# Broadcasting the hot ids across partitions with selector matmuls instead of broadcast DMAs and ScalarE copies, with the second copy held in the hidden-layer PSUM banks

A Trainium2 kernel in raw Bass, reviewed for correctness before it was run.

## The reference

~~~python
import numpy as np
import jax
import jax.numpy as jnp
def _softmax(x, axis=-1):
    return jax.nn.softmax(x, axis=axis)
def _gelu(x):
    return jax.nn.gelu(x, approximate=True)
def _silu(x):
    return jax.nn.silu(x)
def _sigmoid(x):
    return jax.nn.sigmoid(x)
def _layernorm(x, axis=-1, eps=1e-05):
    m = jnp.mean(x, axis=axis, keepdims=True)
    v = jnp.var(x, axis=axis, keepdims=True)
    return (x - m) / jnp.sqrt(v + eps)
def _scatter_add(tgt, idx, src, axis=0):
    return tgt.at[idx].add(src)
def _segment_sum(src, seg, n):
    return jax.ops.segment_sum(src, seg, n)
kernel_name = 'mk_dlrm_tower_d1_rec_r8_2349a2'
def setup_inputs(seed: int=0):
    np.random.seed(seed)
    _w = jnp.asarray
    def _rec_inputs():
        import jax
        import jax.numpy as jnp
        _tk = jax.random.key(seed)
        ids = jnp.stack([jax.random.randint(jax.random.fold_in(_tk, 200 + f), (512,), 0, v, jnp.int32) for f, v in enumerate([125000, 12500, 1250, 1250, 12500, 1000, 1000, 1000, 1250, 12500, 12500, 1250, 12500, 12500, 1250, 12500, 1000, 1250, 12500, 1000, 1250, 1250, 1250, 1250, 1000, 1250])], axis=1)
        tbl_0 = 0.05 * jax.random.normal(jax.random.fold_in(_tk, 500 + 0), (125000, 128), jnp.float32)
        tbl_1 = 0.05 * jax.random.normal(jax.random.fold_in(_tk, 500 + 1), (12500, 128), jnp.float32)
        tbl_2 = 0.05 * jax.random.normal(jax.random.fold_in(_tk, 500 + 2), (1250, 128), jnp.float32)
        tbl_3 = 0.05 * jax.random.normal(jax.random.fold_in(_tk, 500 + 3), (1250, 128), jnp.float32)
        tbl_4 = 0.05 * jax.random.normal(jax.random.fold_in(_tk, 500 + 4), (12500, 128), jnp.float32)
        tbl_5 = 0.05 * jax.random.normal(jax.random.fold_in(_tk, 500 + 5), (1000, 128), jnp.float32)
        tbl_6 = 0.05 * jax.random.normal(jax.random.fold_in(_tk, 500 + 6), (1000, 128), jnp.float32)
        tbl_7 = 0.05 * jax.random.normal(jax.random.fold_in(_tk, 500 + 7), (1000, 128), jnp.float32)
        tbl_8 = 0.05 * jax.random.normal(jax.random.fold_in(_tk, 500 + 8), (1250, 128), jnp.float32)
        tbl_9 = 0.05 * jax.random.normal(jax.random.fold_in(_tk, 500 + 9), (12500, 128), jnp.float32)
        tbl_10 = 0.05 * jax.random.normal(jax.random.fold_in(_tk, 500 + 10), (12500, 128), jnp.float32)
        tbl_11 = 0.05 * jax.random.normal(jax.random.fold_in(_tk, 500 + 11), (1250, 128), jnp.float32)
        tbl_12 = 0.05 * jax.random.normal(jax.random.fold_in(_tk, 500 + 12), (12500, 128), jnp.float32)
        tbl_13 = 0.05 * jax.random.normal(jax.random.fold_in(_tk, 500 + 13), (12500, 128), jnp.float32)
        tbl_14 = 0.05 * jax.random.normal(jax.random.fold_in(_tk, 500 + 14), (1250, 128), jnp.float32)
        tbl_15 = 0.05 * jax.random.normal(jax.random.fold_in(_tk, 500 + 15), (12500, 128), jnp.float32)
        tbl_16 = 0.05 * jax.random.normal(jax.random.fold_in(_tk, 500 + 16), (1000, 128), jnp.float32)
        tbl_17 = 0.05 * jax.random.normal(jax.random.fold_in(_tk, 500 + 17), (1250, 128), jnp.float32)
        tbl_18 = 0.05 * jax.random.normal(jax.random.fold_in(_tk, 500 + 18), (12500, 128), jnp.float32)
        tbl_19 = 0.05 * jax.random.normal(jax.random.fold_in(_tk, 500 + 19), (1000, 128), jnp.float32)
        tbl_20 = 0.05 * jax.random.normal(jax.random.fold_in(_tk, 500 + 20), (1250, 128), jnp.float32)
        tbl_21 = 0.05 * jax.random.normal(jax.random.fold_in(_tk, 500 + 21), (1250, 128), jnp.float32)
        tbl_22 = 0.05 * jax.random.normal(jax.random.fold_in(_tk, 500 + 22), (1250, 128), jnp.float32)
        tbl_23 = 0.05 * jax.random.normal(jax.random.fold_in(_tk, 500 + 23), (1250, 128), jnp.float32)
        tbl_24 = 0.05 * jax.random.normal(jax.random.fold_in(_tk, 500 + 24), (1000, 128), jnp.float32)
        tbl_25 = 0.05 * jax.random.normal(jax.random.fold_in(_tk, 500 + 25), (1250, 128), jnp.float32)
        _rk = jax.random.fold_in(_tk, 7)
        r_dense_features = -0.000520686 + 1.00062 * jax.random.normal(jax.random.fold_in(_rk, 101), (512, 128), jnp.float32)
        W_top1 = 0.0405887 * jax.random.normal(jax.random.fold_in(_tk, 801), (607, 512), jnp.float32)
        W_top2 = 0.0441942 * jax.random.normal(jax.random.fold_in(_tk, 802), (512, 256), jnp.float32)
        W_top3 = 0.0625 * jax.random.normal(jax.random.fold_in(_tk, 803), (256, 1), jnp.float32)
        b_top1 = jnp.zeros((512,), jnp.float32)
        b_top2 = jnp.zeros((256,), jnp.float32)
        return (r_dense_features, ids, tbl_0, tbl_1, tbl_2, tbl_3, tbl_4, tbl_5, tbl_6, tbl_7, tbl_8, tbl_9, tbl_10, tbl_11, tbl_12, tbl_13, tbl_14, tbl_15, tbl_16, tbl_17, tbl_18, tbl_19, tbl_20, tbl_21, tbl_22, tbl_23, tbl_24, tbl_25, W_top1, b_top1, W_top2, b_top2, W_top3)
    r_dense_features, ids, tbl_0, tbl_1, tbl_2, tbl_3, tbl_4, tbl_5, tbl_6, tbl_7, tbl_8, tbl_9, tbl_10, tbl_11, tbl_12, tbl_13, tbl_14, tbl_15, tbl_16, tbl_17, tbl_18, tbl_19, tbl_20, tbl_21, tbl_22, tbl_23, tbl_24, tbl_25, W_top1, b_top1, W_top2, b_top2, W_top3 = _rec_inputs()
    def _L0_rec_setup():
        import jax, jax.numpy as jnp
        import numpy as np
        B, F, D = (2048, 26, 128)
        key = jax.random.key(seed)
        k1, k2 = jax.random.split(key)
        dense_features = jax.random.normal(k1, (B, D), dtype=jnp.float32)
        sparse_values = jax.random.normal(k2, (B, F, D), dtype=jnp.float32)
        return {'dense_features': dense_features, 'sparse_values': sparse_values}
    _L0_rec_all = _L0_rec_setup()
    _L0_rec_in = {k: v for k, v in _L0_rec_all.items() if k in ()}
    del _L0_rec_all
    return {'r_dense_features': r_dense_features, 'ids': ids, 'tbl_0': tbl_0, 'tbl_1': tbl_1, 'tbl_2': tbl_2, 'tbl_3': tbl_3, 'tbl_4': tbl_4, 'tbl_5': tbl_5, 'tbl_6': tbl_6, 'tbl_7': tbl_7, 'tbl_8': tbl_8, 'tbl_9': tbl_9, 'tbl_10': tbl_10, 'tbl_11': tbl_11, 'tbl_12': tbl_12, 'tbl_13': tbl_13, 'tbl_14': tbl_14, 'tbl_15': tbl_15, 'tbl_16': tbl_16, 'tbl_17': tbl_17, 'tbl_18': tbl_18, 'tbl_19': tbl_19, 'tbl_20': tbl_20, 'tbl_21': tbl_21, 'tbl_22': tbl_22, 'tbl_23': tbl_23, 'tbl_24': tbl_24, 'tbl_25': tbl_25, 'W_top1': W_top1, 'b_top1': b_top1, 'W_top2': W_top2, 'b_top2': b_top2, 'W_top3': W_top3}
def reference(r_dense_features, ids, tbl_0, tbl_1, tbl_2, tbl_3, tbl_4, tbl_5, tbl_6, tbl_7, tbl_8, tbl_9, tbl_10, tbl_11, tbl_12, tbl_13, tbl_14, tbl_15, tbl_16, tbl_17, tbl_18, tbl_19, tbl_20, tbl_21, tbl_22, tbl_23, tbl_24, tbl_25, W_top1, b_top1, W_top2, b_top2, W_top3):
    import jax
    import jax.numpy as jnp
    def _L0_rec_ref(dense_features, sparse_values):
        import jax, jax.numpy as jnp
        import numpy as np
        B, F, D = (2048, 26, 128)
        sd = jnp.einsum('bfd,bd->bf', sparse_values, dense_features)
        ss = jnp.einsum('bfd,bgd->bfg', sparse_values, sparse_values)
        iu, ju = jnp.triu_indices(F, k=1)
        pairs = ss[:, iu, ju]
        return jnp.concatenate([dense_features, sd, pairs], axis=1)
    e = jnp.stack([tbl_0[ids[:, 0]], tbl_1[ids[:, 1]], tbl_2[ids[:, 2]], tbl_3[ids[:, 3]], tbl_4[ids[:, 4]], tbl_5[ids[:, 5]], tbl_6[ids[:, 6]], tbl_7[ids[:, 7]], tbl_8[ids[:, 8]], tbl_9[ids[:, 9]], tbl_10[ids[:, 10]], tbl_11[ids[:, 11]], tbl_12[ids[:, 12]], tbl_13[ids[:, 13]], tbl_14[ids[:, 14]], tbl_15[ids[:, 15]], tbl_16[ids[:, 16]], tbl_17[ids[:, 17]], tbl_18[ids[:, 18]], tbl_19[ids[:, 19]], tbl_20[ids[:, 20]], tbl_21[ids[:, 21]], tbl_22[ids[:, 22]], tbl_23[ids[:, 23]], tbl_24[ids[:, 24]], tbl_25[ids[:, 25]]], axis=1)
    z = _L0_rec_ref(r_dense_features, e)
    z = z.reshape(z.shape[0], -1)
    h = jnp.concatenate([z, r_dense_features], axis=1)
    h = jnp.maximum(h @ W_top1 + b_top1, 0.0)
    h = jnp.maximum(h @ W_top2 + b_top2, 0.0)
    y = h @ W_top3
    return y
_drawn_inputs = setup_inputs
def setup_inputs(seed=0):
    import zlib
    import numpy as np
    out = dict(_drawn_inputs(seed))
    spreads = {'b_top1': (0.0, 0.1), 'b_top2': (0.0, 0.1)}
    factors = {}
    for name, (base, spread) in spreads.items():
        noise = np.random.default_rng([zlib.crc32(name.encode()), seed]).standard_normal(out[name].shape)
        drawn = base * np.exp(spread * noise) if base else spread * noise
        out[name] = jnp.asarray(drawn.astype(out[name].dtype))
    for name, factor in factors.items():
        out[name] = (out[name] * factor).astype(out[name].dtype)
    return out
~~~

## The kernel before

This version passed the check below.

~~~python
from contextlib import ExitStack
import concourse.bass as bass
from concourse import mybir
F32 = mybir.dt.float32
F32R = mybir.dt.float32r
I32 = mybir.dt.int32
ALU = mybir.AluOpType
ACT = mybir.ActivationFunctionType
P = 128
BATCH, D, FIELDS = 512, 128, 26
H1, H2 = 512, 256
TILES = BATCH // P
SLOTS = FIELDS + 1
PITCH = 32
QUADS = P // PITCH
STEPS = -(-FIELDS // QUADS)
OC1, OC2 = H1 // P, H2 // P
HOT_ROWS = 1000
HOT = [5, 6, 7, 16, 19]
NHOT = len(HOT)
KT = 8
KP = HOT_ROWS // KT
KP_A = KP // 16 * 16
KS_ACT = [[4, 5, 6] if i % 2 == 0 else [4, 5] for i in range(NHOT)]
RUNS_DVE = [[(0, 2), (2, 4), (7, 8)] if i % 2 == 0 else [(0, 2), (2, 4), (6, 8)] for i in range(NHOT)]
RING = 3
EARLY = 1 + NHOT
SLOT_TABLES = HOT + [f for f in range(FIELDS) if f not in HOT]
COLD = SLOT_TABLES[NHOT:]
BATCHES, _slot = [], EARLY
while _slot < SLOTS:
    _end = min(SLOTS, 1 + QUADS * (-(-_slot // QUADS)))
    BATCHES.append((_slot, _end - _slot))
    _slot = _end
NB = len(BATCHES)
NB_DVE, NB_ACT = len(BATCHES[0::2]), len(BATCHES[1::2])
COLS = QUADS * FIELDS
PARTS = 4
BANKS = 2
PER_BANK = P // QUADS // PARTS // BANKS
BANK = 512
FOLD_DVE, FOLD_ACT = [0, 1], [2, 3]
def build(nc, ins, out):
    with ExitStack() as ctx:
        def sb(name, shape, dt=F32):
            return ctx.enter_context(nc.sbuf_tensor(name, shape, dt))
        def ps(name, shape):
            return ctx.enter_context(nc.psum_tensor(name, shape, F32))
        def sem(name):
            return ctx.enter_context(nc.semaphore(name))
        ids = sb("ids_sb", [P, TILES, FIELDS], I32)
        dense = sb("dense", [P, TILES, D])
        ident = sb("ident", [P, P])
        rows = sb("rows", [P, len(COLD), D])
        early = sb("early", [P, EARLY, BATCH])
        vecs = sb("vecs", [P, P, PITCH])
        dots = sb("dots", [P, STEPS, P])
        w1_dense = sb("w1_dense", [P, 2, H1])
        w1_fold = sb("w1_fold", [P, H1])
        w1_dots = sb("w1_dots", [P, STEPS, H1])
        w2 = sb("w2", [P, OC1, H2])
        w3 = sb("w3", [P, OC2])
        b1 = sb("b1", [P, OC1])
        b2 = sb("b2", [P, OC2])
        h1 = sb("h1", [P, OC1, P])
        h2 = sb("h2", [P, OC2, P])
        y = sb("y", [P, TILES])
        hot_ids = sb("hot_ids", [P, NHOT, BATCH], I32)
        table = sb("table", [P, NHOT, KT, D])
        table_hi = sb("table_hi", [P, NHOT, KT, D], F32R)
        table_lo = sb("table_lo", [P, NHOT, KT, D], F32R)
        row_id = sb("row_id", [P, KT])
        minus_row_id = sb("minus_row_id", [P, KT])
        distance = sb("distance", [P, 3, BATCH])
        one_hot = sb("one_hot", [P, RING, KT, BATCH], F32R)
        ps_dve = ps("ps_dve", [P, 4, P])
        ps_act = ps("ps_act", [P, 4, P])
        ps_gram = ps("ps_gram", [P, 2 * BANKS, BANK])
        ps_h_dve = ps("ps_h_dve", [P, OC1 // 2, P])
        ps_h_act = ps("ps_h_act", [P, OC1 // 2, P])
        ps_h2_dve, ps_h2_act = ps_gram[:, 0, 0:P], ps_gram[:, 1, 0:P]
        ps_y = ps_gram[:, 2, 0:1]
        ps_pick = ps_gram[:, 0:2, :]
        ps_ids = ps_gram[:, 2:4, :]
        s_ids = sem("s_ids")
        s_dense = sem("s_dense")
        s_hot_ids = [sem(f"s_hot_ids{i}") for i in range(2)]
        s_table = [sem(f"s_table{i}") for i in range(NHOT)]
        s_w1 = sem("s_w1")
        s_w2 = sem("s_w2")
        s_zero = sem("s_zero")
        s_ident = sem("s_ident")
        s_row_id = sem("s_row_id")
        s_minus = sem("s_minus")
        s_pad = sem("s_pad")
        s_w1_fold = sem("s_w1_fold")
        s_ps_ids = sem("s_ps_ids")
        s_distance = sem("s_distance")
        s_hi = sem("s_hi")
        s_lo = sem("s_lo")
        s_hot_dve = sem("s_hot_dve")
        s_hot_act = sem("s_hot_act")
        s_picked = sem("s_picked")
        s_pick_read = sem("s_pick_read")
        s_rows = [sem(f"s_rows{g}") for g in range(NB)]
        s_dense_tp = sem("s_dense_tp")
        s_tp = sem("s_tp")
        s_dve_read = sem("s_dve_read")
        s_act_read = sem("s_act_read")
        s_early = sem("s_early")
        s_gram = sem("s_gram")
        s_fold_dve = sem("s_fold_dve")
        s_fold_act = sem("s_fold_act")
        s_h1_dve = sem("s_h1_dve")
        s_h1_act = sem("s_h1_act")
        s_h2 = sem("s_h2")
        s_y = sem("s_y")
        s_h_dve_read = sem("s_h_dve_read")
        s_h_act_read = sem("s_h_act_read")
        s_h2_dve_read = sem("s_h2_dve_read")
        s_h2_act_read = sem("s_h2_act_read")
        s_y_read = sem("s_y_read")
        s_out = sem("s_out")
        DENSE_READ = 1
        def wait_reuse(eng, s, count):
            if not (isinstance(count, int) and count <= 0):
                eng.wait_ge(s, count)
        def steps_made(steps, i, n=0):
            return sum(len(x) for x in steps[:i]) + n
        def slots_block(g):
            s0, n = BATCHES[g]
            return vecs[:, :, s0:s0 + n].rearrange("d p f -> d f p")
        def fold_blocks(samples, part):
            src = ps_gram[:, part % 2 * BANKS:(part % 2 + 1) * BANKS, 0:PER_BANK * COLS].rearrange(
                "a k (g s c) -> a k g s c", g=PER_BANK, s=QUADS)
            dst = dots[:, :, :].rearrange("a j (h k g s) -> a h s k g j", h=PARTS, k=BANKS, g=PER_BANK)
            for s in samples:
                for q in range(QUADS):
                    steps = len(range(q, FIELDS, QUADS))
                    yield (dst[PITCH * q:PITCH * (q + 1), part, s, :, :, 0:steps],
                           src[PITCH * s:PITCH * (s + 1), :, :, s, q:FIELDS:QUADS])
        block = ctx.enter_context(nc.Block())
        @block.sync
        def _(sp):
            def load_table(i):
                whole = ins[f"tbl_{HOT[i]}"].rearrange("(p k) d -> p k d", k=KT)
                sp.dma_start(table[0:KP_A, i], whole[0:KP_A]).then_inc(s_table[i], 16)
                sp.dma_start(table[KP_A:KP, i], whole[KP_A:KP]).then_inc(s_table[i], 16)
            sp.dma_start(ids[:, :, :], ins["ids"].rearrange("(p t) f -> p t f", t=TILES)).then_inc(s_ids, 16)
            sp.dma_start(hot_ids[:, 0, :], ins["hot_ids"][0:1].partition_broadcast(P)).then_inc(s_hot_ids[0], 16)
            load_table(0)
            sp.dma_start(dense[:, :, :], ins["r_dense_features"].rearrange("(p t) d -> p t d", t=TILES)
                         ).then_inc(s_dense, 16)
            load_table(1)
            sp.dma_start(hot_ids[:, 1:, :], ins["hot_ids"][1:].partition_broadcast(P)).then_inc(s_hot_ids[1], 16)
            for i in range(2, NHOT):
                sp.wait_ge(s_hi, i - 1)
                load_table(i)
            sp.wait_ge(s_hi, NHOT - 1)
            sp.dma_start(w1_dense[:, :, :], ins["w1_dense"]).then_inc(s_w1, 16)
            sp.dma_start(w1_dots[:, :, :], ins["w1_dots"]).then_inc(s_w1, 16)
            sp.dma_start(b1[:, :], ins["b_top1"]).then_inc(s_w1, 16)
            sp.dma_start(w2[:, :, :], ins["W_top2"]).then_inc(s_w2, 16)
            sp.dma_start(b2[:, :], ins["b_top2"]).then_inc(s_w2, 16)
            sp.dma_start(w3[:, :], ins["W_top3"]).then_inc(s_w2, 16)
            sp.wait_ge(s_y_read, TILES)
            sp.dma_start(out.rearrange("(p t) o -> p (t o)", t=TILES), y[:, :]).then_inc(s_out, 16)
            sp.wait_ge(s_out, 16)
        @block.gpsimd
        def _(pool):
            nc.gpsimd.memset(ident[:, :], 0.0).then_inc(s_zero, 1)
            nc.gpsimd.iota(row_id[:, :], [[1, KT]], base=0, channel_multiplier=KT,
                           allow_small_or_imprecise_dtypes=True).then_inc(s_row_id, 1)
            pool.wait_ge(s_zero, 1)
            nc.gpsimd.affine_select(out=ident[:, :], in_=ident[:, :], compare_op=ALU.not_equal, fill=1.0,
                                    base=0, pattern=[[-1, P]], channel_multiplier=1).then_inc(s_ident, 1)
            pool.wait_ge(s_ids, 16)
            for t in range(TILES):
                for g, (s0, n) in enumerate(BATCHES):
                    if t >= 1:
                        pool.wait_ge(s_tp, (t - 1) * NB + g + 1)
                    for slot in range(s0, s0 + n):
                        f = SLOT_TABLES[slot - 1]
                        pool.indirect_dma_start(
                            out=rows[:, slot - EARLY, :], out_offset=None, in_=ins[f"tbl_{f}"],
                            in_offset=bass.IndirectOffsetOnAxis(ap=ids[:, t, f:f + 1], axis=0),
                        ).then_inc(s_rows[g], 16)
        @block.tensor
        def _(pe):
            def pick(i):
                pe.wait_ge(s_hi, i + 1)
                if i >= 2:
                    pe.wait_ge(s_pick_read, i - 1)
                for k in range(KT):
                    if k in KS_ACT[i]:
                        pe.wait_ge(s_hot_act, steps_made(KS_ACT, i, KS_ACT[i].index(k) + 1))
                    for n, (k0, _) in enumerate(RUNS_DVE[i]):
                        if k == k0:
                            pe.wait_ge(s_hot_dve, steps_made(RUNS_DVE, i, n + 1))
                    if k == 0:
                        pe.wait_ge(s_lo, i + 1)
                    for part in (table_hi, table_lo):
                        last = pe.matmul(ps_pick[:, i % 2, :], part[0:KP, i, k, :], one_hot[0:KP, i % RING, k, :],
                                         start=(part is table_hi and k == 0), stop=(part is table_lo and k == KT - 1))
                last.then_inc(s_picked, 1)
            def transposes(t, g):
                s0, n = BATCHES[g]
                pe.wait_ge(s_rows[g], t * (16 * n) + 16 * n)
                if g % 2 == 0:
                    bank = ps_dve
                    pe.wait_ge(s_dve_read, t * NB_DVE + (DENSE_READ + g // 2))
                else:
                    bank = ps_act
                    wait_reuse(pe, s_act_read, t * NB_ACT + g // 2)
                for k in range(n):
                    last = pe.transpose(bank[:, k, :], rows[:, s0 - EARLY + k, :], ident[:, :])
                last.then_inc(s_tp, 1)
            def dense_part(t):
                for bank, o0, s_read in ((ps_h_act, OC1 // 2, s_h_act_read), (ps_h_dve, 0, s_h_dve_read)):
                    wait_reuse(pe, s_read, t * (OC1 // 2))
                    for o in range(OC1 // 2):
                        pe.matmul(bank[:, o, :], w1_fold[:, (o0 + o) * P:(o0 + o + 1) * P],
                                  early[:, 0, bass.ds(t * P, P)], start=(o == 0), stop=False,
                                  skip_group_check=True)
            def pe_tile(t, following=True):
                def next_transposes(*batches):
                    for g in batches if following else ():
                        transposes(t + 1, g)
                pe.wait_ge(s_early, t + 1)
                pe.wait_ge(s_dve_read, t * NB_DVE + (DENSE_READ + NB_DVE))
                pe.wait_ge(s_act_read, t * NB_ACT + NB_ACT)
                wait_reuse(pe, s_y_read, t)
                for part in range(PARTS):
                    if part >= 2:
                        pe.wait_ge(s_fold_dve, t * PARTS + (part - 1))
                        pe.wait_ge(s_fold_act, t * PARTS + (part - 1))
                    for g in range(BANKS * PER_BANK):
                        p0 = QUADS * (part * BANKS * PER_BANK + g)
                        c0 = g % PER_BANK * COLS
                        last = pe.matmul(ps_gram[:, part % 2 * BANKS + g // PER_BANK, c0:c0 + COLS],
                                         vecs[:, p0:p0 + QUADS, :], vecs[:, p0:p0 + QUADS, 1:SLOTS],
                                         start=True, stop=True)
                    last.then_inc(s_gram, 1)
                next_transposes(0)
                pe.wait_ge(s_fold_dve, t * PARTS + PARTS)
                pe.wait_ge(s_fold_act, t * PARTS + PARTS)
                for bank, o0, s_done in ((ps_h_act, OC1 // 2, s_h1_act), (ps_h_dve, 0, s_h1_dve)):
                    for o in range(OC1 // 2):
                        for j in range(STEPS):
                            k = PITCH * min(QUADS, FIELDS - QUADS * j)
                            last = pe.matmul(bank[:, o, :], w1_dots[0:k, j, (o0 + o) * P:(o0 + o + 1) * P],
                                             dots[0:k, j, :], start=False, stop=(j == STEPS - 1),
                                             skip_group_check=True)
                    last.then_inc(s_done, 1)
                next_transposes(1, 2)
                for c in (2, 3, 0, 1):
                    pe.wait_ge(s_h_act_read if c >= 2 else s_h_dve_read, t * 2 + (c % 2 + 1))
                    for bank, o in ((ps_h2_act, 1), (ps_h2_dve, 0)):
                        last = pe.matmul(bank, w2[:, c, o * P:(o + 1) * P], h1[:, c, :],
                                         start=(c == 2), stop=(c == 1))
                        if c == 1:
                            last.then_inc(s_h2, 1)
                next_transposes(3)
                pe.wait_ge(s_h2_dve_read, t + 1)
                pe.wait_ge(s_h2_act_read, t + 1)
                for c in range(OC2):
                    last = pe.matmul(ps_y, h2[:, c, :], w3[:, c:c + 1], start=(c == 0), stop=(c == OC2 - 1))
                last.then_inc(s_y, 1)
                if following:
                    transposes(t + 1, 4)
                    dense_part(t + 1)
                next_transposes(*range(5, NB))
            pe.wait_ge(s_ident, 1)
            for i in range(NHOT):
                pick(i)
                if i == 0:
                    pe.wait_ge(s_dense, 16)
                    for t in range(TILES):
                        last = pe.transpose(ps_dve[:, t, :], dense[:, t, :], ident[:, :])
                    last.then_inc(s_dense_tp, 1)
                if i < NB:
                    transposes(0, i)
            for g in range(NHOT, NB):
                transposes(0, g)
            pe.wait_ge(s_pad, 1)
            pe.wait_ge(s_w1, 48)
            pe.wait_ge(s_w2, 48)
            pe.wait_ge(s_w1_fold, 1)
            dense_part(0)
            pe_tile(0)
            with pe.Fori(1, TILES - 1) as t:
                pe_tile(t)
            pe_tile(TILES - 1, following=False)
        @block.vector
        def _(dve):
            nc.vector.memset(vecs[:, :, EARLY:PITCH], 0.0).then_inc(s_pad, 1)
            dve.wait_ge(s_row_id, 1)
            def one_hots(i):
                dve.wait_ge(s_ps_ids, i + 1)
                if i >= RING:
                    dve.wait_ge(s_picked, i - RING + 1)
                for n, (k0, k1) in enumerate(RUNS_DVE[i]):
                    shape = [KP, k1 - k0, BATCH]
                    nc.vector.tensor_tensor(
                        one_hot[0:KP, i % RING, k0:k1, :],
                        ps_ids[0:KP, i % 2, :].unsqueeze(1).to_broadcast(shape),
                        row_id[0:KP, k0:k1].unsqueeze(2).to_broadcast(shape), ALU.is_equal).then_inc(s_hot_dve, 1)
                    if n == 0:
                        dve.wait_ge(s_hi, i + 1)
                        nc.vector.tensor_sub(table_lo[0:KP, i], table[0:KP, i],
                                             table_hi[0:KP, i].bitcast(F32)).then_inc(s_lo, 1)
            def read_transposed(t, g):
                dve.wait_ge(s_tp, t * NB + (g + 1))
                nc.vector.tensor_copy(slots_block(g), ps_dve[:, 0:BATCHES[g][1], :]).then_inc(s_dve_read, 1)
            one_hots(0)
            one_hots(1)
            dve.wait_ge(s_dense_tp, 1)
            nc.vector.tensor_copy(early[:, 0, :], ps_dve[:, :, :].rearrange("d t p -> d (t p)")
                                  ).then_inc(s_dve_read, 1)
            for i in range(2, NHOT):
                one_hots(i)
                if i % 2 == 0:
                    read_transposed(0, i - 2)
            dve.wait_ge(s_w1, 48)
            nc.vector.tensor_add(w1_fold[:, :], w1_dense[:, 0, :], w1_dense[:, 1, :]).then_inc(s_w1_fold, 1)
            dve.wait_ge(s_w2, 48)
            for g in range((NHOT - 1) // 2 * 2, NB, 2):
                read_transposed(0, g)
            def dve_tile(t, following=True):
                def read_next(*batches):
                    for g in batches if following else ():
                        if g % 2 == 0:
                            read_transposed(t + 1, g)
                for part in range(PARTS):
                    dve.wait_ge(s_gram, t * PARTS + (part + 1))
                    for dst, src in fold_blocks(FOLD_DVE, part):
                        last = nc.vector.tensor_copy(dst, src)
                    last.then_inc(s_fold_dve, 1)
                read_next(0)
                dve.wait_ge(s_h1_dve, t + 1)
                for o in range(OC1 // 2):
                    nc.vector.tensor_scalar(h1[:, o, :], ps_h_dve[:, o, :], b1[:, o:o + 1], 0.0,
                                            ALU.add, ALU.max).then_inc(s_h_dve_read, 1)
                read_next(1, 2)
                dve.wait_ge(s_h2, t * OC2 + OC2)
                nc.vector.tensor_scalar(h2[:, 0, :], ps_h2_dve, b2[:, 0:1], 0.0,
                                        ALU.add, ALU.max).then_inc(s_h2_dve_read, 1)
                read_next(3)
                dve.wait_ge(s_y, t + 1)
                nc.vector.tensor_copy(y[:, bass.ds(t, 1)], ps_y).then_inc(s_y_read, 1)
                read_next(*range(4, NB))
            dve_tile(0)
            with dve.Fori(1, TILES - 1) as t:
                dve_tile(t)
            dve_tile(TILES - 1, following=False)
        @block.scalar
        def _(act):
            act.wait_ge(s_row_id, 1)
            nc.scalar.mul(minus_row_id[:, :], row_id[:, :], -1.0).then_inc(s_minus, 1)
            def ids_to_psum(i):
                act.wait_ge(s_hot_ids[min(i, 1)], 16)
                if i >= 2:
                    act.wait_ge(s_hot_dve, steps_made(RUNS_DVE, i - 1))
                nc.scalar.copy(ps_ids[:, i % 2, :], hot_ids[:, i, :]).then_inc(s_ps_ids, 1)
            def read_picked(i):
                act.wait_ge(s_picked, i + 1)
                nc.scalar.copy(early[:, 1 + i, :], ps_pick[:, i % 2, :]).then_inc(s_pick_read, 1)
            def read_transposed(t, g):
                act.wait_ge(s_tp, t * NB + (g + 1))
                nc.scalar.copy(slots_block(g), ps_act[:, 0:BATCHES[g][1], :]).then_inc(s_act_read, 1)
            def place_early(t):
                act.wait_ge(s_gram, t * PARTS)
                nc.scalar.copy(vecs[:, :, 0:EARLY].rearrange("d p f -> d f p"),
                               early[:, :, bass.ds(t * P, P)]).then_inc(s_early, 1)
            def round_table(i):
                act.wait_ge(s_table[i], 32)
                nc.scalar.copy(table_hi[0:KP, i], table[0:KP, i]).then_inc(s_hi, 1)
            ids_to_psum(0)
            round_table(0)
            act.wait_ge(s_minus, 1)
            for i in range(NHOT):
                if i >= 1:
                    act.wait_ge(s_hot_act, steps_made(KS_ACT, i))
                for n, k in enumerate(KS_ACT[i]):
                    nc.scalar.activation(distance[0:KP, n, :], hot_ids[0:KP, i, :], ACT.Abs,
                                         bias=minus_row_id[0:KP, k:k + 1]).then_inc(s_distance, 1)
                if i + 1 < NHOT:
                    ids_to_psum(i + 1)
                if i >= RING:
                    act.wait_ge(s_picked, i - RING + 1)
                for n, k in enumerate(KS_ACT[i]):
                    act.wait_ge(s_distance, steps_made(KS_ACT, i, n + 1))
                    nc.scalar.activation(one_hot[0:KP, i % RING, k, :], distance[0:KP, n, :], ACT.Relu,
                                         bias=1.0, scale=-1.0).then_inc(s_hot_act, 1)
                if i + 1 < NHOT:
                    round_table(i + 1)
                if i >= 1:
                    read_picked(i - 1)
                if i >= 2 and i % 2 == 1:
                    read_transposed(0, i - 2)
            act.wait_ge(s_dve_read, DENSE_READ)
            act.wait_ge(s_pick_read, NHOT - 1)
            nc.scalar.copy(vecs[:, :, 0:NHOT].rearrange("d p f -> d f p"), early[:, 0:NHOT, 0:P])
            act.wait_ge(s_picked, NHOT)
            nc.scalar.copy(vecs[:, :, NHOT:EARLY].rearrange("d p f -> d (f p)"),
                           ps_pick[:, (NHOT - 1) % 2, 0:P]).then_inc(s_early, 1)
            read_picked(NHOT - 1)
            for g in range(NHOT // 2 * 2 - 1, NB, 2):
                read_transposed(0, g)
            act.wait_ge(s_pick_read, NHOT)
            act.wait_ge(s_w1, 48)
            act.wait_ge(s_w2, 48)
            def act_tile(t, following=True):
                def read_next(*batches):
                    for g in batches if following else ():
                        if g % 2 == 1:
                            read_transposed(t + 1, g)
                for part in range(PARTS):
                    act.wait_ge(s_gram, t * PARTS + (part + 1))
                    for dst, src in fold_blocks(FOLD_ACT, part):
                        last = nc.scalar.copy(dst, src)
                    last.then_inc(s_fold_act, 1)
                if following:
                    place_early(t + 1)
                act.wait_ge(s_h1_act, t + 1)
                for o in range(OC1 // 2, OC1):
                    nc.scalar.activation(h1[:, o, :], ps_h_act[:, o - OC1 // 2, :], ACT.Relu,
                                         bias=b1[:, o:o + 1]).then_inc(s_h_act_read, 1)
                read_next(1, 2)
                act.wait_ge(s_h2, t * OC2 + 1)
                nc.scalar.activation(h2[:, 1, :], ps_h2_act, ACT.Relu,
                                     bias=b2[:, 1:2]).then_inc(s_h2_act_read, 1)
                read_next(3, *range(4, NB))
            act_tile(0)
            with act.Fori(1, TILES - 1) as t:
                act_tile(t)
            act_tile(TILES - 1, following=False)
def lay_out(inputs):
    import numpy as np
    arrays = {n: np.ascontiguousarray(inputs[n])
              for n in ["r_dense_features", "ids"] + [f"tbl_{f}" for f in range(FIELDS)]}
    arrays["hot_ids"] = np.ascontiguousarray(
        arrays["ids"][:, HOT].reshape(P, TILES, NHOT).transpose(2, 1, 0).reshape(NHOT, BATCH))
    w1 = np.asarray(inputs["W_top1"])
    pairs = w1[D:D + SLOTS * (SLOTS - 1) // 2]
    row_of = {pair: r for r, pair in enumerate((a, b) for a in range(SLOTS) for b in range(a + 1, SLOTS))}
    vector = [0] + [1 + f for f in SLOT_TABLES]
    arrays["w1_dense"] = np.ascontiguousarray(np.stack([w1[:D], w1[-D:]], axis=1))
    w1_dots = np.zeros((P, STEPS, H1), w1.dtype)
    for b in range(1, SLOTS):
        j, q = divmod(b - 1, QUADS)
        for a in range(b):
            w1_dots[PITCH * q + a, j] = pairs[row_of[min(vector[a], vector[b]), max(vector[a], vector[b])]]
    arrays["w1_dots"] = w1_dots
    arrays["b_top1"] = np.ascontiguousarray(np.asarray(inputs["b_top1"]).reshape(OC1, P).T)
    arrays["b_top2"] = np.ascontiguousarray(np.asarray(inputs["b_top2"]).reshape(OC2, P).T)
    arrays["W_top2"] = np.ascontiguousarray(np.asarray(inputs["W_top2"]).reshape(OC1, P, H2).transpose(1, 0, 2))
    arrays["W_top3"] = np.ascontiguousarray(np.asarray(inputs["W_top3"]).reshape(OC2, P).T)
    return arrays
def kernel(**inputs):
    import concourse.bacc as bacc
    from concourse.bass_utils import run_bass_kernel_spmd
    nc = bacc.Bacc("TRN2", target_bir_lowering=False, num_devices=1)
    arrays = lay_out(inputs)
    ins = {n: nc.dram_tensor(f"in_{n}", a.shape, mybir.dt.from_np(a.dtype), kind="ExternalInput").ap()
           for n, a in arrays.items()}
    out = nc.dram_tensor("out_y", (BATCH, 1), F32, kind="ExternalOutput").ap()
    build(nc, ins, out)
    r = run_bass_kernel_spmd(nc, [{f"in_{n}": a for n, a in arrays.items()}], core_ids=[0])
    return r.results[0]["out_y"]
~~~

## The change

The ids of the five 1000-row tables in `HOT` are now loaded once as a compact five-row tile, and TensorE spreads each row over all 128 partitions by a K=5 matmul with a 0/1 selector. Each broadcast lands twice, in `ps_ids` for VectorE's equality tests and in the still idle `ps_h_bank` for ScalarE's distance pass, so that the two engines read different PSUM banks. This removes the partition-broadcast DMAs and the `ids_to_psum` copies from ScalarE's start-up path. The main loop over batch tiles keeps its schedule and uses the first 256 columns of each `ps_h_bank` bank as before.

~~~diff
--- before.py
+++ after.py
@@ -64,9 +64,12 @@
         b2 = sb("b2", [P, OC2])
         h1 = sb("h1", [P, OC1, P])
         h2 = sb("h2", [P, OC2, P])
         y = sb("y", [P, TILES])
-        hot_ids = sb("hot_ids", [P, NHOT, BATCH], I32)
+        hot_ids = sb("hot_ids", [NHOT, BATCH], I32)
+        hot_ids_r = sb("hot_ids_r", [NHOT, BATCH], F32R)
+        ones_row = sb("ones_row", [NHOT, NHOT, P])
+        ones_row_r = sb("ones_row_r", [NHOT, NHOT, P], F32R)
         table = sb("table", [P, NHOT, KT, D])
         table_hi = sb("table_hi", [P, NHOT, KT, D], F32R)
         table_lo = sb("table_lo", [P, NHOT, KT, D], F32R)
         row_id = sb("row_id", [P, KT])
@@ -75,17 +78,18 @@
         one_hot = sb("one_hot", [P, RING, KT, BATCH], F32R)
         ps_dve = ps("ps_dve", [P, 4, P])
         ps_act = ps("ps_act", [P, 4, P])
         ps_gram = ps("ps_gram", [P, 2 * BANKS, BANK])
-        ps_h_dve = ps("ps_h_dve", [P, OC1 // 2, P])
-        ps_h_act = ps("ps_h_act", [P, OC1 // 2, P])
+        ps_h_bank = ps("ps_h_bank", [P, 2, BANK])
+        ps_h_dve = ps_h_bank[:, 0, 0:H1 // 2].rearrange("h (o p) -> h o p", p=P)
+        ps_h_act = ps_h_bank[:, 1, 0:H1 // 2].rearrange("h (o p) -> h o p", p=P)
         ps_h2_dve, ps_h2_act = ps_gram[:, 0, 0:P], ps_gram[:, 1, 0:P]
         ps_y = ps_gram[:, 2, 0:1]
         ps_pick = ps_gram[:, 0:2, :]
         ps_ids = ps_gram[:, 2:4, :]
         s_ids = sem("s_ids")
         s_dense = sem("s_dense")
-        s_hot_ids = [sem(f"s_hot_ids{i}") for i in range(2)]
+        s_hot_ids = sem("s_hot_ids")
         s_table = [sem(f"s_table{i}") for i in range(NHOT)]
         s_w1 = sem("s_w1")
         s_w2 = sem("s_w2")
         s_zero = sem("s_zero")
@@ -93,8 +97,12 @@
         s_row_id = sem("s_row_id")
         s_minus = sem("s_minus")
         s_pad = sem("s_pad")
         s_w1_fold = sem("s_w1_fold")
+        s_ones = sem("s_ones")
+        s_ones_row = sem("s_ones_row")
+        s_ones_row_r = sem("s_ones_row_r")
+        s_hot_ids_r = sem("s_hot_ids_r")
         s_ps_ids = sem("s_ps_ids")
         s_distance = sem("s_distance")
         s_hi = sem("s_hi")
         s_lo = sem("s_lo")
@@ -146,14 +154,13 @@
                 whole = ins[f"tbl_{HOT[i]}"].rearrange("(p k) d -> p k d", k=KT)
                 sp.dma_start(table[0:KP_A, i], whole[0:KP_A]).then_inc(s_table[i], 16)
                 sp.dma_start(table[KP_A:KP, i], whole[KP_A:KP]).then_inc(s_table[i], 16)
             sp.dma_start(ids[:, :, :], ins["ids"].rearrange("(p t) f -> p t f", t=TILES)).then_inc(s_ids, 16)
-            sp.dma_start(hot_ids[:, 0, :], ins["hot_ids"][0:1].partition_broadcast(P)).then_inc(s_hot_ids[0], 16)
+            sp.dma_start(hot_ids[:, :], ins["hot_ids"]).then_inc(s_hot_ids, 16)
             load_table(0)
             sp.dma_start(dense[:, :, :], ins["r_dense_features"].rearrange("(p t) d -> p t d", t=TILES)
                          ).then_inc(s_dense, 16)
             load_table(1)
-            sp.dma_start(hot_ids[:, 1:, :], ins["hot_ids"][1:].partition_broadcast(P)).then_inc(s_hot_ids[1], 16)
             for i in range(2, NHOT):
                 sp.wait_ge(s_hi, i - 1)
                 load_table(i)
             sp.wait_ge(s_hi, NHOT - 1)
@@ -167,8 +174,13 @@
             sp.dma_start(out.rearrange("(p t) o -> p (t o)", t=TILES), y[:, :]).then_inc(s_out, 16)
             sp.wait_ge(s_out, 16)
         @block.gpsimd
         def _(pool):
+            nc.gpsimd.memset(ones_row[:, :, :], 1.0).then_inc(s_ones, 1)
+            pool.wait_ge(s_ones, 1)
+            nc.gpsimd.affine_select(out=ones_row[:, :, :], in_=ones_row[:, :, :], compare_op=ALU.is_equal, fill=0.0,
+                                    base=0, pattern=[[-1, NHOT], [0, P]], channel_multiplier=1
+                                    ).then_inc(s_ones_row, 1)
             nc.gpsimd.memset(ident[:, :], 0.0).then_inc(s_zero, 1)
             nc.gpsimd.iota(row_id[:, :], [[1, KT]], base=0, channel_multiplier=KT,
                            allow_small_or_imprecise_dtypes=True).then_inc(s_row_id, 1)
             pool.wait_ge(s_zero, 1)
@@ -186,8 +198,13 @@
                             in_offset=bass.IndirectOffsetOnAxis(ap=ids[:, t, f:f + 1], axis=0),
                         ).then_inc(s_rows[g], 16)
         @block.tensor
         def _(pe):
+            def spread_ids(i):
+                for bank in (ps_ids, ps_h_bank):
+                    last = pe.matmul(bank[:, i % 2, :], ones_row_r[:, i, :], hot_ids_r[:, :],
+                                     start=True, stop=True)
+                last.then_inc(s_ps_ids, 1)
             def pick(i):
                 pe.wait_ge(s_hi, i + 1)
                 if i >= 2:
                     pe.wait_ge(s_pick_read, i - 1)
@@ -269,11 +286,17 @@
                 if following:
                     transposes(t + 1, 4)
                     dense_part(t + 1)
                 next_transposes(*range(5, NB))
+            pe.wait_ge(s_ones_row_r, 1)
+            pe.wait_ge(s_hot_ids_r, 1)
+            spread_ids(0)
+            spread_ids(1)
             pe.wait_ge(s_ident, 1)
             for i in range(NHOT):
                 pick(i)
+                if i + 2 < NHOT:
+                    spread_ids(i + 2)
                 if i == 0:
                     pe.wait_ge(s_dense, 16)
                     for t in range(TILES):
                         last = pe.transpose(ps_dve[:, t, :], dense[:, t, :], ident[:, :])
@@ -292,8 +315,10 @@
                 pe_tile(t)
             pe_tile(TILES - 1, following=False)
         @block.vector
         def _(dve):
+            dve.wait_ge(s_ones_row, 1)
+            nc.vector.tensor_copy(ones_row_r[:, :, :], ones_row[:, :, :]).then_inc(s_ones_row_r, 1)
             nc.vector.memset(vecs[:, :, EARLY:PITCH], 0.0).then_inc(s_pad, 1)
             dve.wait_ge(s_row_id, 1)
             def one_hots(i):
                 dve.wait_ge(s_ps_ids, i + 1)
@@ -354,15 +379,12 @@
                 dve_tile(t)
             dve_tile(TILES - 1, following=False)
         @block.scalar
         def _(act):
+            act.wait_ge(s_hot_ids, 16)
+            nc.scalar.copy(hot_ids_r[:, :], hot_ids[:, :]).then_inc(s_hot_ids_r, 1)
             act.wait_ge(s_row_id, 1)
             nc.scalar.mul(minus_row_id[:, :], row_id[:, :], -1.0).then_inc(s_minus, 1)
-            def ids_to_psum(i):
-                act.wait_ge(s_hot_ids[min(i, 1)], 16)
-                if i >= 2:
-                    act.wait_ge(s_hot_dve, steps_made(RUNS_DVE, i - 1))
-                nc.scalar.copy(ps_ids[:, i % 2, :], hot_ids[:, i, :]).then_inc(s_ps_ids, 1)
             def read_picked(i):
                 act.wait_ge(s_picked, i + 1)
                 nc.scalar.copy(early[:, 1 + i, :], ps_pick[:, i % 2, :]).then_inc(s_pick_read, 1)
             def read_transposed(t, g):
@@ -374,19 +396,17 @@
                                early[:, :, bass.ds(t * P, P)]).then_inc(s_early, 1)
             def round_table(i):
                 act.wait_ge(s_table[i], 32)
                 nc.scalar.copy(table_hi[0:KP, i], table[0:KP, i]).then_inc(s_hi, 1)
-            ids_to_psum(0)
             round_table(0)
             act.wait_ge(s_minus, 1)
             for i in range(NHOT):
                 if i >= 1:
                     act.wait_ge(s_hot_act, steps_made(KS_ACT, i))
+                act.wait_ge(s_ps_ids, i + 1)
                 for n, k in enumerate(KS_ACT[i]):
-                    nc.scalar.activation(distance[0:KP, n, :], hot_ids[0:KP, i, :], ACT.Abs,
+                    nc.scalar.activation(distance[0:KP, n, :], ps_h_bank[0:KP, i % 2, :], ACT.Abs,
                                          bias=minus_row_id[0:KP, k:k + 1]).then_inc(s_distance, 1)
-                if i + 1 < NHOT:
-                    ids_to_psum(i + 1)
                 if i >= RING:
                     act.wait_ge(s_picked, i - RING + 1)
                 for n, k in enumerate(KS_ACT[i]):
                     act.wait_ge(s_distance, steps_made(KS_ACT, i, n + 1))
~~~

## The check

The check is the build for the chip, then a run in the instruction-level simulator with its race detector on. The run must end, and the outputs must be finite and agree with the reference within bounds. The ways it can end:

A. it passes
B. a data race: two accesses to the same memory (SBUF, PSUM or DRAM) that nothing orders, a PSUM bank conflict among them
C. a semaphore race: a wait that different increments can meet, or an increment or clear that is not ordered with a wait and can change what the wait sees
D. deadlock or hang: instructions wait on each other for ever, whether the build finds the cycle, the simulator stops, or the run times out
E. NaN or inf turns up in an output or on the way
F. wrong values: finite, but they differ from the reference by more than the check allows
G. a read of memory that was never written or still holds another tile's data, or an access out of bounds
H. the build refuses the kernel: no space, an operand or instruction that the hardware rules do not allow, or a check of the builder such as low-precision accumulation
I. the chip stops the program with an error

## The review, before the run

**PSUM reuse between broadcasts (highest risk).** `spread_ids(i + 2)` overwrites `ps_ids[:, i % 2]` and `ps_h_bank[:, i % 2]`, with no wait of its own. It stands after `pick(i)`.
- `pick(i)` waits `s_hot_dve` at every `k0` of `RUNS_DVE[i]`. The k0 values are 0, 2 and 7 for even i, and 0, 2 and 6 for odd i. All three VectorE reads of that bank are therefore finished.
- `pick(i)` also waits `s_hot_act` for every k in `KS_ACT[i]`. Each Relu that raises it first waited `s_distance`, so every Abs read of `ps_h_bank[0:KP, i % 2, :]` is finished as well.
- The dropped ScalarE wait in `ids_to_psum` is thus replaced by waits TensorE already makes.

**Bank conflicts.** VectorE reads only `ps_ids` and ScalarE reads only `ps_h_bank`, so the two never share a bank here. TensorE fills bank i%2 while readers may be on bank (i+1)%2. `pick` stays in `ps_gram` banks 0 and 1.

**Handover to the hidden layer.** `dense_part(0)` follows `pick(3)` and `pick(4)` in TensorE order, so ScalarE's last reads of both banks are done. The broadcast leaves written bits set on all 512 columns. Under the Trainium skill's PSUM page, the `start=(o == 0)` matmul clears the bits of the whole 2 KiB bank. The o=1 block then overwrites, and no ids leak into the sums.

**Counts.** `s_ps_ids` rises once per `spread_ids`, on the later of two matmuls, in order 0 to 4. Both readers wait i+1. The earlier `ps_ids` matmul is covered by TensorE order, as in `transposes`. `s_ones`, `s_ones_row`, `s_ones_row_r` and `s_hot_ids_r` each get one increment and a wait of 1. `s_hot_ids` gets one DMA and a wait of 16.

**Deadlock.** Pool makes `ones_row` first, VectorE casts it first and ScalarE casts the ids first, so spreads 0 and 1 run early.
- ScalarE at i=2 needs `s_ps_ids` 3, which follows `pick(0)`; that needs only work of i=0 and `s_hi` 1.
- ScalarE at i=3 needs `pick(1)` and at i=4 `pick(2)`. Both depend on earlier one-hots, and `pick(2)` also on `read_picked(0)`, which ScalarE issues at i=1.
- `transposes(0, 2)` waits `s_dve_read` 2, which VectorE gives after `one_hots(2)`; `spread_ids(2)` is already issued.
- `transposes(0, 3)` waits `s_act_read` 1, given at ScalarE's i=3. No cycle was found.

**Selector.** The affine value is p − i. The existing identity uses `not_equal` to keep zeros and fill 1.0. By the same convention `is_equal` keeps 1.0 where p = i and fills 0.0 elsewhere. The pattern counts 5 and 128 match the free shape. The in-place pass waits `s_ones`.

**Shapes and initialisation.** `hot_ids` in DRAM is already (5, 512). The matmul contracts 5 partitions, all written, and gives 128 × 512 fp32, exactly one bank. Both `rearrange` views give [128, 2, 128].

**Space.** PSUM needs 2+2+8+4 = 16 KiB per partition, exactly the eight banks. SBUF loses 10 KiB of `hot_ids` and gains 9 KiB.

**Numerics.** Each output is one id plus four zero products. Ids reach 999, so ten significant bits must survive `F32R`. VectorE tests equality and ScalarE uses 1−|distance|, so a rounded id would pick the wrong row. Nothing in the code proves the width of `F32R`, but the hi/lo table split suggests a moderately wide mantissa. Both operands are produced by casting writes into `F32R` tiles, as the accepted `table_hi` and `one_hot` are.

**Least trust.** The new `F32R` matmul in `spread_ids`: its exactness for ids up to 999, and the builder's acceptance of K=5 in that dtype. Next is `is_equal` in `affine_select` with a zero step. The synchronisation closes.

Chances: A 86, B 4, C 1, D 2, E 1, F 2, G 1, H 3, I 0.

Forecast: A.

## The result

The version passed the check.

## An earlier try

An earlier version of this change failed with a data race:

~~~text
PsumBankConflict: PSUM bank conflict (core 0): Activation READ(ps_gram) and the earlier DVE READ(ps_gram) both use PSUM bank 4, partitions 0-31, and nothing orders them: the earlier instruction is DVE instruction #3 and engine Activation is only synchronized with DVE instructions through #1. Two engines may not access one 2048-byte PSUM bank within the same 32-partition quadrant at the same time, reads included and whether or not their bytes overlap (here partitions 0-124 on DVE and 0-124 on Activation): the bank is one single-ported RAM per partition and the hardware does not arbitrate. On trn2 the NEFF runs to completion and NRT reports TRAINIUM_NC_ERROR_TYPE_PSUM_COLLISION (NRT_EXEC_COMPLETED_WITH_ERR, code 1004), a colliding read can return corrupted data and a colliding Activation or DVE write is mostly dropped; measured for every pairing of a PE write, an Activation read or write and a DVE read or write in one block, clean across quadrants and across banks. Order the two with a semaphore wait, or put them on different banks. (neuron-cc's scheduler fences such pairs, in a pass concourse does not run; Tile serializes the accesses to each PSUM bank.)
[cut]
~~~

From that version to this one:

~~~diff
--- before.py
+++ after.py
@@ -79,8 +79,9 @@
         ps_dve = ps("ps_dve", [P, 4, P])
         ps_act = ps("ps_act", [P, 4, P])
         ps_gram = ps("ps_gram", [P, 2 * BANKS, BANK])
-        ps_h_dve = ps("ps_h_dve", [P, OC1 // 2, P])
-        ps_h_act = ps("ps_h_act", [P, OC1 // 2, P])
+        ps_h_bank = ps("ps_h_bank", [P, 2, BANK])
+        ps_h_dve = ps_h_bank[:, 0, 0:H1 // 2].rearrange("h (o p) -> h o p", p=P)
+        ps_h_act = ps_h_bank[:, 1, 0:H1 // 2].rearrange("h (o p) -> h o p", p=P)
         ps_h2_dve, ps_h2_act = ps_gram[:, 0, 0:P], ps_gram[:, 1, 0:P]
         ps_y = ps_gram[:, 2, 0:1]
         ps_pick = ps_gram[:, 0:2, :]
@@ -199,8 +200,10 @@
         @block.tensor
         def _(pe):
             def spread_ids(i):
-                pe.matmul(ps_ids[:, i % 2, :], ones_row_r[:, i, :], hot_ids_r[:, :],
-                          start=True, stop=True).then_inc(s_ps_ids, 1)
+                for bank in (ps_ids, ps_h_bank):
+                    last = pe.matmul(bank[:, i % 2, :], ones_row_r[:, i, :], hot_ids_r[:, :],
+                                     start=True, stop=True)
+                last.then_inc(s_ps_ids, 1)
             def pick(i):
                 pe.wait_ge(s_hi, i + 1)
                 if i >= 2:
@@ -401,7 +404,7 @@
                     act.wait_ge(s_hot_act, steps_made(KS_ACT, i))
                 act.wait_ge(s_ps_ids, i + 1)
                 for n, k in enumerate(KS_ACT[i]):
-                    nc.scalar.activation(distance[0:KP, n, :], ps_ids[0:KP, i % 2, :], ACT.Abs,
+                    nc.scalar.activation(distance[0:KP, n, :], ps_h_bank[0:KP, i % 2, :], ACT.Abs,
                                          bias=minus_row_id[0:KP, k:k + 1]).then_inc(s_distance, 1)
                 if i >= RING:
                     act.wait_ge(s_picked, i - RING + 1)
~~~

## Which parts matter

Each of these was run through the same check:

- the change without its part at lines 150 to 171 (from `sp.dma_start(hot_ids[:, 0, :], ins["hot_ids"][0:1].partition_broadcast`) of the kernel before: was refused by the build ("IndexError: too many indices for AP: access pattern is 2-dimensional, but 3 were indexed /   line 484, in kernel: build(nc, ins, out) /   line 151, in build: @block.sync")

## Why

**Two readers of one broadcast.** The earlier try decides this place. There `spread_ids` wrote only `ps_ids`, and ScalarE's Abs read `ps_ids[0:KP, i % 2, :]` while VectorE's `is_equal` read the same slice. Both waited for TensorE, and nothing ordered them against each other. The detector named PSUM bank 4, Activation READ against DVE READ.

The bank number fits the layout. `ps_dve` and `ps_act` take banks 0 and 1, `ps_gram` takes 2 to 5, so `ps_ids[:, 0, :]` is bank 4. In the kernel before, VectorE read PSUM but ScalarE's Abs read `hot_ids` in SBUF, so the conflict arose only with the new source.

The passing version writes the row twice, `for bank in (ps_ids, ps_h_bank):`. VectorE keeps banks 4 and 5, and ScalarE reads banks 6 and 7. Given two writes but a ScalarE read left on `ps_ids`, the code would again have both readers on one bank.

**One increment for two matmuls.** `last.then_inc(s_ps_ids, 1)` sits on the second matmul, into `ps_h_bank`. VectorE's copy is the first, and TensorE's matmuls complete in program order, so both readers are covered by `s_ps_ids` ≥ i+1.

**Overwriting a bank.** `spread_ids(i + 2)` has no wait of its own. It stands after `pick(i)`, which waits `s_hot_dve` at each `k0` up to `steps_made(RUNS_DVE, i, 3)`. Those are all three VectorE reads of that copy.

`pick(i)` also waits `s_hot_act` for each k in `KS_ACT[i]`. Each Relu that raises it first waits the `s_distance` of its Abs, so the ScalarE reads are finished too. Placing the spread before `pick(i)` would leave the write unordered with those reads (not run).

**Handover to the main loop.** The last Abs reads are i=3 in bank 7 and i=4 in bank 6. `dense_part(0)` follows every pick. Gram part 1 writes `ps_gram` 2 and 3 after the same picks, so it is ordered behind VectorE's last reads of `ps_ids`.

The spreads leave ids and set written bits across both `ps_h_bank` banks. The Trainium skill's PSUM page states that a first matmul clears the bits of its whole bank. `start=(o == 0)` therefore overwrites, and the o=1 block finds clear bits. With no `start` there, ids would be added to the hidden sums (not run). Afterwards `ps_h_dve` is bank 6 and `ps_h_act` bank 7, so the later VectorE and ScalarE reads stay apart.

**Selector and uninitialised bytes.** All of `ones_row` is set to 1.0 and then kept only where p − i is 0. All five partitions of both operands are written before the K=5 matmul, and its output fills all 128 partitions.

**Numerics.** Each broadcast value is one id times 1 plus four zeros. VectorE tests equality and ScalarE uses 1 − distance, so an id rounded by even one would select a wrong row or none. The pass shows that the drawn ids, all below 1000, survive `F32R` in the simulator well enough for the check.

**The part left out.** Lines 150 to 171 hold the new `hot_ids` load and Pool's `ones_row` steps. Leaving them out brought back the old `sync` loads and was refused, because `hot_ids[:, 0, :]` puts three indices on a two-dimensional tile. It shows only that the load and the tile's shape belong together.

**Not settled.** No run isolates the waits in `pick`, the `start` flag, the selector or the `F32R` rounding. No timing is shown.

## On a chip

The simulator pass does not show that an `F32R` matmul on the chip carries ids up to 999 exactly; nothing shown gives that dtype's width. By the skill's PSUM page an overlap of two engines on one bank and 32-partition quadrant ends on the chip with status 1004 and can return wrong data, near the edge of the overlap even without the error, and the code avoids it here by separate banks rather than by a semaphore between the two readers.

## The review in hindsight

The forecast was right. The step that decided it is "VectorE reads only `ps_ids` and ScalarE reads only `ps_h_bank`, so the two never share a bank here", which is exactly what the earlier try lacked. The reuse argument through `s_hot_dve`, `s_hot_act` and `s_distance`, and the bit clearing at `start=(o == 0)`, also hold by the code.

There is one small gap. The handover paragraph follows only `ps_h_bank` into the hidden layer. `ps_ids` is `ps_gram[:, 2:4, :]`, which Gram part 1 writes, and the review does not trace that. The same picks order it, so the conclusion stands.

The place it trusted least was the `F32R` matmul, while the failure on record was the shared bank, which its second paragraph closed.

## What to carry to other kernels

When an operand moves from SBUF to PSUM, list every engine that reads each bank, because two reads of one bank and quadrant by different engines need an order just as a read and a write do. A wait that both readers make on the producer does not order them with each other; the earlier try failed on exactly that. A second copy in an idle bank takes these two reads apart. Then check that every read of the copy is ordered before the next write to its bank, and that the next owner's accumulation starts with a matmul that clears the written bits on the quadrants it uses.
